# A change to a kernel

A Trainium2 kernel in Tile for eight cores. Each change is traced through the code before it is run; then its result is given, and at the end why.

## The inputs

From the reference program:

~~~python
kernel_name = 'mk_vit_tower_cls_d1_tok_img1024_r4_1e375f'
~~~

The reference program's inputs, by name, type and shape, before any split over the cores:

~~~text
x: bfloat16 [8, 512, 256, 4]
cls_tok: bfloat16 [1, 1, 256]
L0_tok_weight: bfloat16 [256, 4]
L0_tok_weighted_sum: bfloat16 [256, 256]
L0_attn_w_qkv: bfloat16 [768, 256]
L0_attn_b_qkv: bfloat16 [768]
L0_attn_w_out: bfloat16 [256, 256]
L0_attn_b_out: bfloat16 [256]
L0_ffn_W_router: bfloat16 [256, 8]
L0_ffn_W_gate: bfloat16 [8, 256, 512]
L0_ffn_b_gate: bfloat16 [8, 512]
L0_ffn_W_up: bfloat16 [8, 256, 512]
L0_ffn_b_up: bfloat16 [8, 512]
L0_ffn_W_out: bfloat16 [8, 512, 256]
L0_ffn_b_out: bfloat16 [8, 256]
~~~

## The kernel

This version passes the check below. Parts that the changes do not touch are left out, as marked.

~~~python
import numpy as np
import ml_dtypes
import concourse.bass as bass
from concourse import mybir
from concourse.libnrt import PhysicalAddress, logical_to_physical_core_id
from concourse.replica_groups import get_dma_mask_from_physical
BF = mybir.dt.bfloat16
F16 = mybir.dt.float16
U16 = mybir.dt.uint16
F32 = mybir.dt.float32
U32 = mybir.dt.uint32
I32 = mybir.dt.int32
ACT = mybir.ActivationFunctionType
OP = mybir.AluOpType
AX = mybir.AxisListType
NTOK = 513
NP = 528
NQ = 544
NG = 65
TT = 88
E = 8
HALVES = [(0, 257), (257, 271)]
NEWTON = 2
PIECES = [(0, 2), (2, 2), (4, 1), (5, 1)]
SENDS = [(0, 1), (1, 1), (2, 1), (4, 1), (3, 1), (5, 1)]
def input_shard_spec():
    return {"x": (("core_a", "core_b", "hbm"), None, None, None)}
def _consts():
    q = np.arange(128)
    ident = np.eye(128)
    blk = (q[:, None] // 16 == np.arange(8)[None, :]).astype(np.float64)
    iota8 = np.tile(np.arange(8)[None, :], (128, 1))
    d16 = (q[:, None] % 16 == np.arange(16)[None, :]).astype(np.float64)
    tri = (q[:, None] < q[None, :]).astype(np.float64)
    i128 = np.tile(q[None, :], (128, 1))
    i16 = np.tile(np.arange(16)[None, :], (128, 1))
    ct = np.tile((np.arange(8)[:, None] - np.arange(8)[None, :] + 6).reshape(1, 64), (128, 1))
    dec = np.tile(np.array([[0] + [-1] * 8]), (128, 1))
    return np.concatenate([ident, blk, iota8, d16, tri, i128, i16, ct, dec, q[:, None]], 1).astype(ml_dtypes.bfloat16)
def _consts16():
    q = np.arange(128)
    rep2 = 2.0 * (q[:, None] % 16 == q[None, :] % 16)
    itok = np.tile(1 + np.arange(NP)[None, :], (128, 1))
    tok = 1 + q[:, None] + TT * np.arange(6)[None, :]
    return np.concatenate([rep2, itok, tok], 1).astype(np.float16)
def kernel(tc, ins, outs):
    nc = tc.nc
    out = outs[0]
    pe, dve, act, pool = nc.tensor, nc.vector, nc.scalar, nc.gpsimd
    cnp = _consts()
    cdram = nc.inline_tensor(cnp, name="consts_tbl")
    cnp16 = _consts16()
    cdram16 = nc.inline_tensor(cnp16, name="consts16_tbl")
    with (
        tc.tile_pool(name="sb", bufs=1) as sb,
        tc.tile_pool(name="wk", bufs=2) as wk,
        tc.tile_pool(name="ps", bufs=4, space=bass.MemoryType.PSUM) as ps,
    ):
        def pst(name, tag="m"):
            return ps.tile([128, 512], F32, name=name, tag=tag, bufs=4 if tag == "m" else 2)
        def psb(name, tag="m"):
            return ps.tile([128, 1024], BF, name=name, tag=tag, bufs=4 if tag == "m" else 2)
        groups8 = [list(range(8))]
        mine = [sb.tile([TT, nt, 256], BF, name=f"mine{i}") for i, (t0, nt) in enumerate(SENDS)]
        with tc.manual_schedule():
            _compute(tc, nc, ins, cnp, cdram, cnp16, cdram16, sb, wk, pst, psb, mine)
        e01 = sb.tile([TT, 2, 8, 256], BF, name="every01", tag="u2")
        every = [e01[:, 0], e01[:, 1]] + [sb.tile([TT, 8, 256], BF, name=f"every{i + 2}", tag=t)[:] for i, t in enumerate(("u3", "eC", "hc", "kd"))]
# ... lines 69 to 90 left out
def _compute(tc, nc, ins, cnp, cdram, cnp16, cdram16, sb, wk, pst, psb, mine):
    pe, dve, act, pool = nc.tensor, nc.vector, nc.scalar, nc.gpsimd
    if True:
        xs = sb.tile([128, 4, 1024], BF, name="xs", tag="u2")
        xin = ins["x"].rearrange("a (t p) i d -> p (a t) (i d)", p=128)
        cst = sb.tile([128, cnp.shape[1]], BF, name="cst")
        ws = sb.tile([128, 2, 256], BF, name="ws")
        wd = sb.tile([128, 2, 4], BF, name="wd")
# ... lines 99 to 101 left out
        for t in range(2):
            pool.dma_start(out=xs[:, t, :], in_=xin[:, t, :])
        for t in range(2, 4):
            nc.sync.dma_start(out=xs[:, t, :], in_=xin[:, t, :])
# ... lines 106 to 115 left out
        clsr = sb.tile([1, 256], BF, name="clsr")
        nc.sync.dma_start(out=clsr[:], in_=ins["cls_tok"].rearrange("a b c -> (a b) c"))
        wqkv = sb.tile([128, 6, 256], BF, name="wqkv", tag="wqkv")
        nc.sync.dma_start(out=wqkv[:], in_=ins["L0_attn_w_qkv"].rearrange("(k p) c -> p k c", p=128))
        wor = sb.tile([128, 2, 256], BF, name="wor")
        nc.sync.dma_start(out=wor[:], in_=ins["L0_attn_w_out"].rearrange("(k p) c -> p k c", p=128))
        bqkv = ins["L0_attn_b_qkv"]
        bq = sb.tile([8, 32], BF, name="bq")
        nc.sync.dma_start(out=bq[:], in_=bqkv[0:256].rearrange("(h c) -> h c", c=32))
        bkv = sb.tile([16, 2, 16], BF, name="bkv")
        nc.sync.dma_start(out=bkv[:], in_=bqkv[256:768].rearrange("(t h c) -> h t c", t=2, c=16))
        bo = sb.tile([1, 256], BF, name="bo")
        nc.sync.dma_start(out=bo[:], in_=ins["L0_attn_b_out"].rearrange("(a c) -> a c", a=1))
        wr = sb.tile([128, 2, 8], BF, name="wr")
        nc.sync.dma_start(out=wr[:], in_=ins["L0_ffn_W_router"].rearrange("(k p) e -> p k e", p=128))
        bgu = sb.tile([64, 128], BF, name="bgu")
        nc.sync.dma_start(out=bgu[0:32, :], in_=ins["L0_ffn_b_gate"].rearrange("e (m p) -> (e m) p", p=128))
        nc.sync.dma_start(out=bgu[32:64, :], in_=ins["L0_ffn_b_up"].rearrange("e (m p) -> (e m) p", p=128))
        bout = sb.tile([8, 256], BF, name="bout")
        nc.sync.dma_start(out=bout[:], in_=ins["L0_ffn_b_out"][:, :])
        wg = sb.tile([128, E, 2, 512], BF, name="wg")
        wu = sb.tile([128, E, 2, 512], BF, name="wu")
        wf = sb.tile([128, E, 4, 256], BF, name="wf")
        c16 = sb.tile([128, cnp16.shape[1]], F16, name="c16")
# ... lines 140 to 143 left out
        bge = sb.tile([8, 8, 128], BF, name="bge")
# ... lines 145 to 149 left out
        warm = sb.tile([128, 512], BF, name="warm")
# ... lines 151 to 154 left out
        ones = sb.tile([128, 128], BF, name="ones")
        dve.memset(ones[:], 1.0 / 256.0)
        act.preload_act_table_set("natural_log_exp_and_others")
        eps1 = sb.tile([128, 1], F32, name="eps1")
        dve.memset(eps1[:], 1e-5)
        nones = sb.tile([128, 128], BF, name="nones")
        dve.memset(nones[:], -1.0 / 256.0)
        onesb = sb.tile([TT, 128], BF, name="onesb")
        dve.memset(onesb[:], 1.0)
        onerow = sb.tile([1, 208], BF, name="onerow")
        dve.memset(onerow[:], 1.0)
        xT = sb.tile([128, 8, NP], BF, name="xT", tag="u3")
        dve.memset(xT[:, :, 0:1], 0.0)
        dve.memset(xT[:, :, NTOK:NP], 0.0)
        hn = sb.tile([128, 2, NQ], BF, name="hn")
        dve.memset(hn[:, :, NP:NQ], 0.0)
        wo = sb.tile([128, 2, 512], BF, name="wo")
        pool.memset(wo[:], 0.0)
        for k in range(2):
            for d2 in range(2):
                pool.tensor_copy(out=wo[:, k, 128:384].rearrange("p (j e) -> p j e", e=16)[:, :, d2 * 8:d2 * 8 + 8],
                                 in_=wor[:, k, :].rearrange("p (j e) -> p j e", e=16)[:, :, d2:16:2])
        hnp = sb.tile([128, 1 + NP, 2], BF, name="hnp")
        o9 = sb.tile([TT, 9], I32, name="o9")
        h1b, hlo, sq2 = [], [], []
        one32 = sb.tile([128, 1], F32, name="one32")
        for pi, (t0, nt) in enumerate(PIECES):
            cn = nt * TT
            for nm, lst in (("h1b", h1b), ("hlo", hlo), ("sqb", sq2)):
                lst.append(sb.tile([128, 2, cn + 40], BF, name=f"{nm}{pi}"))
        def pads():
            pool.memset(hnp[:, 0:1, :], 0.0)
            pool.memset(o9[:], 0)
            pool.memset(one32[:], 1.0)
            for pi, (t0, nt) in enumerate(PIECES):
                for lst in (h1b, hlo, sq2):
                    pool.memset(lst[pi][:, :, nt * TT:nt * TT + 40], 0.0)
        dg = sb.tile([128, 2, 4, 128], BF, name="dg")
        wdf = sb.tile([128, 2, 4], F32, name="wdf")
        dve.tensor_copy(out=wdf[:], in_=wd[:])
        for d in range(4):
            dve.tensor_scalar(out=dg[:, 0, d, :], in0=ident, scalar1=wdf[:, 0, d:d + 1], scalar2=None, op0=OP.mult)
            act.mul(dg[:, 1, d, :], ident, wdf[:, 1, d:d + 1])
        wemb = sb.tile([128, 2, 4, 256], BF, name="wemb", tag="wemb")
        for oc in range(2):
            for ic in range(2):
                p = pst("wembp")
                pe.matmul(p[:, :], lhsT=ws[:, oc, ic * 128:(ic + 1) * 128], rhs=dg[:, oc].rearrange("p d o -> p (d o)"), start=True, stop=True)
                eng = act.copy if ic == 0 else dve.tensor_copy
                eng(out=wemb[:, ic, :, oc * 128:(oc + 1) * 128], in_=p[:, :].rearrange("p (d o) -> p d o", d=4))
        h32 = sb.tile([128, 2, NP], F32, name="h32")
        h16 = sb.tile([128, 2, NP], BF, name="h16")
        for t in range(4):
            p = psb("xtp")
            xv = xs[:, t, :].rearrange("p (i d) -> p i d", d=4)
            for ic in range(2):
                for d in range(4):
                    k = ic * 4 + d
                    pe.transpose(p[:, k * 128:(k + 1) * 128], xv[:, ic * 128:(ic + 1) * 128, d], ident)
            eng = act.copy if t % 2 == 1 else dve.tensor_copy
            eng(out=xT[:, :, 1 + t * 128:1 + (t + 1) * 128], in_=p[:, :].rearrange("p (k n) -> p k n", k=8))
        def embed(c0, cn, oc):
            p = pst("hp")
            for k in range(8):
                pe.matmul(p[:, 0:cn], lhsT=wemb[:, k // 4, k % 4, oc * 128:(oc + 1) * 128], rhs=xT[:, k, c0:c0 + cn],
                          start=(k == 0), stop=(k == 7 and c0 > 0), skip_group_check=True)
            if c0 == 0:
                pe.matmul(p[:, 0:1], lhsT=clsr[0:1, oc * 128:(oc + 1) * 128], rhs=onerow[:, 0:1], start=False, stop=True, skip_group_check=True)
            act.copy(out=h16[:, oc, c0:c0 + cn], in_=p[:, 0:cn])
            dve.tensor_copy(out=h32[:, oc, c0:c0 + cn], in_=p[:, 0:cn])
        def ln_var(sq, nt, tag):
            var = pst("var", tag)
            for t in range(nt):
                for oc in range(2):
                    pe.matmul(var[0:TT, t:t + 1], lhsT=sq[:, oc, t * TT:(t + 1) * TT], rhs=ones[:, 0:1], start=(oc == 0), stop=(oc == 1), skip_group_check=True)
            return var
        def rstd(var, eps, *outs):
            lv_ = wk.tile([TT, 6], F32, name="lnv")
            act.activation(lv_[:], var[0:TT, 0:6], ACT.Ln, bias=eps) if eps is not None else act.activation(lv_[:], var[0:TT, 0:6], ACT.Ln)
            for o in outs:
                act.activation(o, lv_[:], ACT.Exp, scale=-0.5)
        def ln_bcast(rs, t0, nt, tag):
            rb = pst("rb", tag)
            for t in range(nt):
                for k in range(2):
                    pe.matmul(rb[:, t * TT:(t + 1) * TT], lhsT=rs[:, k, t0 + t:t0 + t + 1].to_broadcast([TT, 128]), rhs=ident[0:TT, 0:TT], start=(k == 0), stop=(k == 1), skip_group_check=True)
            return rb[:, 0:nt * TT].unsqueeze(1).to_broadcast([128, 2, nt * TT])
        hc1 = sb.tile([128, 2, NP], F32, name="hc1", tag="hc")
        sq1 = sb.tile([128, 2, NP], BF, name="sq1", tag="sq")
        def mean1(c0, cn):
            mean = pst("mean", "t")
            for oc in range(2):
                pe.matmul(mean[:, 0:cn], lhsT=ones[:], rhs=h16[:, oc, c0:c0 + cn], start=(oc == 0), stop=(oc == 1))
            return mean
        def center1(mean, c0, cn):
            dve.tensor_tensor(out=hc1[:, :, c0:c0 + cn], in0=h32[:, :, c0:c0 + cn], in1=mean[:, 0:cn].unsqueeze(1).to_broadcast([128, 2, cn]), op=OP.subtract)
        def square1(c0, cn):
            act.activation(sq1[:, :, c0:c0 + cn], hc1[:, :, c0:c0 + cn], ACT.Square)
        sets = [(s, 128 + 16 * s) for s in range(16)] + [(16 + s, 16 * s - 128) for s in range(9, 16)]
        wsh = sb.tile([128, 23, 256], BF, name="wsh", tag="wsh")
        wpos = {sid: j for j, (sid, _) in enumerate(sets)}
        def windows(a, eng, tag="t"):
            grp = sets[a:a + 4]
            n = len(grp)
            p = psb("wop", tag)
            for j, (sid, off) in enumerate(grp):
                for oc in range(2):
                    pe.transpose(p[:, j * 256 + oc * 128:j * 256 + (oc + 1) * 128], wo[:, oc, off:off + 128], ident)
            if eng is None:
                return lambda e: e(out=wsh[:, a:a + n, :], in_=p[:, 0:n * 256].rearrange("p (s c) -> p s c", s=n))
            eng(out=wsh[:, a:a + n, :], in_=p[:, 0:n * 256].rearrange("p (s c) -> p s c", s=n))
        embed(*HALVES[0], 0)
# ... lines 267 to 271 left out
        square1(*HALVES[0])
        windows(20, act.copy, "acc")
        mb = mean1(*HALVES[1])
        center1(mb, *HALVES[1])
        square1(*HALVES[1])
        wrh = sb.tile([128, 2, 8], BF, name="wrh")
        wrl = sb.tile([128, 2, 8], BF, name="wrl")
        wrf = sb.tile([128, 2, 8], F32, name="wrf")
        def router_weights():
            p = pst("wrm", "t")
            for kc in range(2):
                pe.matmul(p[:, 0:8], lhsT=nones[:], rhs=wr[:, kc, :], start=(kc == 0), stop=(kc == 1), skip_group_check=True)
            dve.tensor_tensor(out=wrf[:], in0=p[:, 0:8].unsqueeze(1).to_broadcast([128, 2, 8]), in1=wr[:], op=OP.add)
            dve.tensor_copy(out=wrh[:], in_=wrf[:])
            dve.tensor_tensor(out=wrl[:], in0=wrf[:], in1=wrh[:], op=OP.subtract)
        wqT = sb.tile([128, 2, 256], BF, name="wqT")
        wkT = sb.tile([128, 2, 16, 2, 16], BF, name="wkT")
        wvT = sb.tile([128, 2, 16, 16], BF, name="wvT")
        wtp = []
        for kc in range(2):
# ... lines 292 to 295 left out
            if kc == 0:
                windows(0, dve.tensor_copy, "acc")
                windows(4, dve.tensor_copy, "m")
        tokf = sb.tile([TT, 6], F32, name="tokf")
        dve.tensor_copy(out=tokf[:], in_=tokv[0:TT, :])
        iopf = sb.tile([128, 1], F32, name="iopf")
        dve.tensor_copy(out=iopf[:], in_=iop)
        epsr = sb.tile([1, 12], BF, name="epsr")
        ehi = float(ml_dtypes.bfloat16(1e-5))
        dve.memset(epsr[:, 0:6], ehi)
        dve.memset(epsr[:, 6:12], 1e-5 - ehi)
        lvp = psb("lvp", "acc")
        pe.transpose(lvp[0:16, 0:16], bkv[:, 1, :], ident[0:16, 0:16])
        var1 = ln_var(sq1, 6, "acc")
        for kc, p in enumerate(wtp):
            act.copy(out=wqT[:, kc, :], in_=p[:, 0:256])
            for dup in range(2):
                act.copy(out=wkT[:, kc, :, dup, :], in_=p[:, 256:512].rearrange("c (g d) -> c g d", d=16))
            if kc == 0:
                rs1 = wk.tile([TT, 2, 6], BF, name="lnrs")
                y1 = wk.tile([TT, 6], F32, name="lny1")
                rstd(var1, eps1[0:TT, :], rs1[:, 0, :], y1[:])
                dve.tensor_tensor(out=rs1[:, 1, :], in0=y1[:], in1=rs1[:, 0, :], op=OP.subtract)
            act.copy(out=wvT[:, kc].rearrange("c d g -> c g d"), in_=p[:, 512:768].rearrange("c (g d) -> c g d", d=16))
        windows(8, act.copy, "m")
        rbb = [ln_bcast(rs1, t0, 3, "m") for t0 in (0, 3)]
        blkf = sb.tile([128, 8], F32, name="blkf")
        dve.tensor_copy(out=blkf[:], in_=blk)
        lq = sb.tile([8, 4, 32], BF, name="lq")
        dve.tensor_copy(out=lq[:], in_=bq[:].unsqueeze(1).to_broadcast([8, 4, 32]))
        lk = sb.tile([16, 8, 16], BF, name="lk")
        dve.tensor_copy(out=lk[:], in_=bkv[:, 0, :].unsqueeze(1).to_broadcast([16, 8, 16]))
        lvt = sb.tile([16, 16], BF, name="lvt")
        dve.tensor_copy(out=lvt[:], in_=lvp[0:16, 0:16])
        par16 = sb.tile([16, 2], F32, name="par16")
        dve.tensor_reduce(out=par16[:], in_=d16[0:16, :].rearrange("p (a t) -> p t a", t=2), axis=AX.X, op=OP.add)
        lv = sb.tile([16, 4, 2, 16], BF, name="lv")
        for d2 in range(2):
            dve.tensor_scalar(out=lv[:, :, d2, :], in0=lvt[:].unsqueeze(1).to_broadcast([16, 4, 16]), scalar1=par16[:, d2:d2 + 1], scalar2=None, op0=OP.mult)
            pair = sb.tile([16, 8], BF, name="pair")
        dve.tensor_tensor(out=pair[:], in0=d16[0:16, 0:16:2], in1=d16[0:16, 1:16:2], op=OP.add)
        for r, c0 in zip(rbb, (0, 3 * TT)):
            cn = 3 * TT
            dve.tensor_tensor(out=hn[:, :, c0:c0 + cn], in0=hc1[:, :, c0:c0 + cn], in1=r, op=OP.mult)
        bT = sb.tile([128, 32], F32, name="bT")
        p = pst("btp", "acc")
        pe.matmul(p[:, 0:8], lhsT=lq[:].rearrange("k a b -> k (a b)"), rhs=ident[0:8, 0:8], start=True, stop=True, skip_group_check=True)
        pe.matmul(p[:, 8:24], lhsT=lk[:].rearrange("k a b -> k (a b)"), rhs=ident[0:16, 0:16], start=True, stop=True, skip_group_check=True)
        pe.matmul(p[:, 24:32], lhsT=lv[:].rearrange("k a b c -> k (a b c)"), rhs=pair[:], start=True, stop=True, skip_group_check=True)
        dve.tensor_copy(out=bT[:], in_=p[:, 0:32])
        boT = sb.tile([128, 2], F32, name="boT")
        p = pst("bop", "acc")
        for oc in range(2):
            pe.matmul(p[:, oc:oc + 1], lhsT=bo[0:1, oc * 128:(oc + 1) * 128], rhs=onerow[:, 0:1], start=True, stop=True, skip_group_check=True)
        dve.tensor_copy(out=boT[:], in_=p[:, 0:2])
        bguT = sb.tile([128, 64], F32, name="bguT")
        p = psb("bgp", "t")
        pe.transpose(p[:, 0:64], bgu[:, :], ident[0:64, 0:64])
        act.copy(out=bguT[:], in_=p[:, 0:64])
        router_weights()
        nident = sb.tile([128, 128], BF, name="nident")
        act.mul(nident[:], ident, -1.0)
        windows(12, dve.tensor_copy, "m")
        qd = sb.tile([128, 136, 8], BF, name="qd")
        kd = sb.tile([128, 136, 16], BF, name="kd")
        vd = sb.tile([128, 130, 8], BF, name="vd")
        qx = sb.tile([128, 136, 8, 8], BF, name="qx", tag="u1")
        vx = sb.tile([128, 130, 8, 8], BF, name="vx", tag="u2")
        hv = [hn[:, kc, :].rearrange("p (a v b) -> p a v b", v=4, b=4) for kc in range(2)]
        def qkv(nheads, per, width, boff, wsel, rsel, dst, on_act):
            for i, b0 in enumerate(range(0, nheads, per)):
                nb = min(per, nheads - b0)
                p = pst("qkv")
                n = nb * width
                for hh in range(nb):
                    for kc in range(2):
                        for v in range(4):
                            pe.matmul(p[32 * v:32 * v + 32, hh * width:(hh + 1) * width], lhsT=wsel(kc, b0 + hh), rhs=rsel(kc, v),
                                      start=(kc == 0), stop=(kc == 1), skip_group_check=True, tile_position=(0, 32 * v))
                if on_act[i]:
                    for hh in range(nb):
                        act.activation(dst[:, :, b0 + hh], p[:, hh * width:(hh + 1) * width], ACT.Identity, bias=bT[:, boff + b0 + hh:boff + b0 + hh + 1])
                else:
                    dve.tensor_tensor(out=dst[:, :, b0:b0 + nb].rearrange("p g h -> p h g"), in0=p[:, 0:n].rearrange("p (h i) -> p h i", i=width),
                                      in1=bT[:, boff + b0:boff + b0 + nb].unsqueeze(2).to_broadcast([128, nb, width]), op=OP.add)
                yield
        for _ in qkv(8, 3, 136, 0, lambda kc, h: wqT[:, kc, 32 * h:32 * h + 32], lambda kc, v: hv[kc][:, :, v, :], qd, (0, 0, 0)):
            pass
        pool.tensor_scalar(out=qx[:, :, 7, :], in0=qd[:], scalar1=blkf[:, 7:8], scalar2=None, op0=OP.mult)
        for k in range(7):
            dve.tensor_scalar(out=qx[:, :, k, :], in0=qd[:], scalar1=blkf[:, k:k + 1], scalar2=None, op0=OP.mult)
        for _ in qkv(16, 3, 136, 8, lambda kc, h: wkT[:, kc, h].rearrange("c a d -> c (a d)"), lambda kc, v: hv[kc][:, :, v, :], kd, (1, 1, 1, 1, 0, 0)):
            pass
        vs = qkv(8, 3, 130, 24, lambda kc, h: wvT[:, kc, 2 * h:2 * h + 2, :].rearrange("c a d -> c (a d)"), lambda kc, v: hn[:, kc, v:v + 517:4], vd, (1, 1, 0))
        qxv = qx[:].rearrange("p g a b -> p g (a b)")
        vxv = vx[:].rearrange("p g a b -> p g (a b)")
        for oc in range(2):
            pool.tensor_scalar(out=h32[:, oc, :], in0=h32[:, oc, :], scalar1=boT[:, oc:oc + 1], scalar2=None, op0=OP.add)
        pads()
        blocks = ((0, 6), (6, 12), (12, 17))
        oall = sb.tile([128, 16, NG], BF, name="oall")
        st = [{} for _ in blocks]
        def scores(j, half):
            t0, t1 = blocks[j]
            if half == 0:
                st[j].update(s=pst("s"), m=(t1 - t0) * 4, nb=t1 - t0)
            s_ = st[j]["s"]
            for t in (range(t0, t0 + 3) if half == 0 else range(t0 + 3, t1)):
                for b in range(4):
                    for sp in range(2):
                        g = (2 * t + sp) * 4 + b
                        c = ((t - t0) * 4 + b) * 16
                        pe.matmul(s_[64 * sp:64 * sp + 64, c:c + 16], lhsT=qxv[:, g, :], rhs=kd[:, g, :], start=(t == t0 and b == 0), stop=False,
                                  skip_group_check=True, tile_position=(0, 64 * sp))
        def rowmax(j):
            m = st[j]["m"]
            mx = wk.tile([128, 24], BF, name="smx")
            dve.tensor_reduce(out=mx[:, 0:m], in_=st[j]["s"][:, 0:m * 16].rearrange("p (i g) -> p i g", g=16), axis=AX.X, op=OP.max)
            st[j]["mx"] = mx
        def expo(j):
            m, s_ = st[j]["m"], st[j]["s"]
            pe.matmul(s_[:, 0:m * 16].rearrange("p (i g) -> p i g", g=16), lhsT=nident[:], rhs=st[j]["mx"][:, 0:m].unsqueeze(2).to_broadcast([128, m, 16]), start=False, stop=True, skip_group_check=True)
            pex = wk.tile([128, 24, 16], BF, name="pex", bufs=3)
            act.activation(pex[:, 0:m], s_[:, 0:m * 16].rearrange("p (i g) -> p i g", g=16), ACT.Exp, scale=1.0 / 16.0)
            st[j]["pex"] = pex
        def sums(j):
            m, pex = st[j]["m"], st[j]["pex"]
            zs = st[j]["zs"] = wk.tile([128, 24], F32, name="zs", bufs=3)
            dve.tensor_reduce(out=zs[:, 0:m], in_=pex[:, 0:m], axis=AX.X, op=OP.add)
            dve.reciprocal(out=zs[:, 0:m], in_=zs[:, 0:m])
        def norm(j):
            m, pex, zs = st[j]["m"], st[j]["pex"], st[j]["zs"]
            pn = wk.tile([128, 24, 2, 16], BF, name="pn", bufs=3)
            dve.tensor_tensor(out=pn[:, 0:m], in0=pex[:, 0:m].unsqueeze(2).to_broadcast([128, m, 2, 16]), in1=zs[:, 0:m].unsqueeze(2).unsqueeze(3).to_broadcast([128, m, 2, 16]), op=OP.mult)
            st[j]["pn"] = pn
        def transp(j):
            nb, pn = st[j]["nb"], st[j]["pn"]
            tp = psb("tp", "t")
            for t in range(nb):
                pe.transpose(tp[:, t * 128:(t + 1) * 128], pn[:, 4 * t:4 * t + 4].rearrange("p a b c -> p (a b c)"), ident)
            pt = wk.tile([128, 6, 128], BF, name="ptile")
            act.copy(out=pt[:, 0:nb, :], in_=tp[:, 0:nb * 128].rearrange("p (t c) -> p t c", c=128))
            st[j]["pt"] = pt
        def attend(j):
            t0, t1 = blocks[j]
            pt = st[j]["pt"]
            ov = pst("ov", "acc")
            i0, i1 = 4 * t0, min(4 * t1, NG)
            for t in range(t0, t1):
                for k8 in range(8):
                    kap = 8 * t + k8
                    if kap >= 2 * NG:
                        continue
                    i, s = kap // 2, kap % 2
                    pe.matmul(ov[64 * s:64 * s + 64, (i - i0) * 16:(i - i0 + 1) * 16], lhsT=vxv[:, kap, :], rhs=pt[:, t - t0, k8 * 16:(k8 + 1) * 16],
                              start=True, stop=True, skip_group_check=True, tile_position=(0, 64 * s))
            st[j].update(ov=ov, i0=i0, i1=i1)
        def oall_copy(j):
            ov, i0, i1 = st[j]["ov"], st[j]["i0"], st[j]["i1"]
            n = min(i1, NG - 1) - i0
            dve.tensor_copy(out=oall[:, :, i0:i0 + n], in_=ov[:, 0:n * 16].rearrange("p (i h) -> p h i", h=16))
            if i0 + n < i1:
                act.mul(oall[:, :, NG - 1], ov[:, n * 16:(n + 1) * 16], blkf[:, 0:1])
        def heat(*ws):
            p = pst("heat")
            for w in ws:
                pe.matmul(p[:, 0:w], lhsT=warm[:, 0:128], rhs=warm[:, 0:w], start=True, stop=True, skip_group_check=True)
        def vxa(k):
            act.mul(vx[:, :, k, :], vd[:], blkf[:, k:k + 1])
        def vxd(k):
            dve.tensor_scalar(out=vx[:, :, k, :], in0=vd[:], scalar1=blkf[:, k:k + 1], scalar2=None, op0=OP.mult)
        next(vs)
        next(vs)
        scores(0, 0)
        scores(0, 1)
        rowmax(0)
        next(vs)
        for k in (0, 1):
            pool.tensor_scalar(out=vx[:, :, k, :], in0=vd[:], scalar1=blkf[:, k:k + 1], scalar2=None, op0=OP.mult)
        vxd(2)
        vxd(3)
        expo(0)
        scores(1, 0)
        scores(1, 1)
        vxa(5)
        sums(0)
        rowmax(1)
        norm(0)
        heat(512, 512)
        expo(1)
        vxa(6)
        vxa(7)
        scores(2, 0)
        scores(2, 1)
        sums(1)
        vxd(4)
        rowmax(2)
        heat(512, 256)
        transp(0)
        heat(512)
        norm(1)
        expo(2)
        w16 = windows(16, None, "m")
        transp(1)
        w16(act.copy)
        attend(0)
        sums(2)
        norm(2)
        heat(512)
        transp(2)
        attend(1)
        oall_copy(0)
        attend(2)
        oall_copy(1)
        oall_copy(2)
        heat(512, 512, 512)
        rows = [(t0 * TT, nt * TT) for (t0, nt) in PIECES]
        NPC = len(PIECES)
        hc2 = sb.tile([128, 2, NP], F32, name="hc2", tag="hc")
        h1f = sb.tile([128, 2, NP], F32, name="h1f", tag="u2")
        jobs = []
        for h in range(16):
            for par in range(2):
                s = (h + 8 * par) % 16
                base = 32 * h + (h + 8 * par) // 16
                jobs.append((h, par, s, base, 33 if par == 0 else 32))
                if s > 8:
                    jobs.append((h, par, 16 + s, base + 1, 32))
        ys = [None] * NPC
        def yview(pi):
            return ys[pi][:, :].rearrange("p (o n) -> p o n", o=2)[:, :, 0:rows[pi][1]]
        def cols(a, pi):
            c0, cn = rows[pi]
            return a[:, :, c0:c0 + cn]
        def body(a, pi):
            return a[pi][:, :, 0:rows[pi][1]]
        def outproj(pi):
            c0, cn = rows[pi]
            y = ys[pi] = pst("y")
            first = True
            for oc in range(2):
                yo = oc * 256
                for (h, par, sid, r0, nu) in jobs:
                    lo, hi = max(r0, c0), min(r0 + nu, c0 + cn)
                    if lo < hi:
                        a = par + 2 * (lo - r0)
                        n = hi - lo
                        pe.matmul(y[:, yo + lo - c0:yo + hi - c0], lhsT=wsh[:, wpos[sid], oc * 128:(oc + 1) * 128], rhs=oall[:, (h % 2) * 8 + h // 2, a:a + 2 * (n - 1) + 1:2],
                                  start=first, stop=False, skip_group_check=True)
                        first = False
                        yield
                if c0 + cn > NTOK:
                    pe.matmul(y[:, yo + NTOK - c0:yo + cn], lhsT=warm[0:8, 0:128], rhs=warm[0:8, 0:c0 + cn - NTOK], start=False, stop=False, skip_group_check=True)
        means = {}
        def h1v(pi):
            return cols(h1f, pi)
        def add_out(pi):
            dve.tensor_tensor(out=h1v(pi), in0=yview(pi), in1=cols(h32, pi), op=OP.add)
            act.copy(out=body(h1b, pi), in_=h1v(pi))
        def low_out(pi, eng):
            eng.tensor_tensor(out=body(hlo, pi), in0=h1v(pi), in1=body(h1b, pi), op=OP.subtract)
        def add_out_dve(pi):
            dve.tensor_tensor(out=body(h1b, pi), in0=yview(pi), in1=cols(h32, pi), op=OP.add)
            dve.tensor_tensor(out=h1v(pi), in0=yview(pi), in1=cols(h32, pi), op=OP.add)
        def mean_out(pi):
            c0, cn = rows[pi]
            m = means[pi] = pst("mean", "m")
            for kc in range(2):
                pe.matmul(m[:, 0:cn], lhsT=nones[:], rhs=h1b[pi][:, kc, 0:cn], start=(kc == 0), stop=(kc == 1), skip_group_check=True)
        def center_out(pi):
            c0, cn = rows[pi]
            dve.tensor_tensor(out=cols(hc2, pi), in0=h1v(pi), in1=means[pi][:, 0:cn].unsqueeze(1).to_broadcast([128, 2, cn]), op=OP.add)
        def center_pool(pi):
            c0, cn = rows[pi]
            ms = wk.tile([128, 176], F32, name="rbs")
            act.copy(out=ms[:, 0:cn], in_=means[pi][:, 0:cn])
            pool.tensor_tensor(out=cols(hc2, pi), in0=h1v(pi), in1=ms[:, 0:cn].unsqueeze(1).to_broadcast([128, 2, cn]), op=OP.add)
        def square_out(pi):
            act.activation(body(sq2, pi), cols(hc2, pi), ACT.Square)
        NV = [TT] * 5 + [NTOK - 5 * TT]
        mx = sb.tile([TT, 6, 8], F32, name="mx")
        ix = sb.tile([TT, 6, 8], U32, name="ix")
        oh = sb.tile([TT, 2, 6, 8], BF, name="oh")
        oht = sb.tile([TT, 2, 6, 8], F16, name="oht")
        ohm = sb.tile([TT, 2, 6, 8], F32, name="ohm")
        rf = sb.tile([TT, 2, 6], F32, name="rf")
        asl = sb.tile([TT, 2, 6, 128], F16, name="asl", tag="wemb")
        adl = sb.tile([TT, 2, 6, 128], F16, name="adl", tag="wqkv")
        zps = [None] * NPC
        lgb = []
        def logits(pi):
            nt = PIECES[pi][1]
            p = zps[pi] = pst("lg", "t" if pi < 2 else "m")[:, 0:32]
            terms = ((h1b, wrh), (h1b, wrl), (hlo, wrh))
            for j in range(nt):
                n = 0
                for a, w in terms:
                    for kc in range(2):
                        pe.matmul(p[:, j * 8:j * 8 + 8], lhsT=a[pi][:, kc, j * TT:j * TT + 128], rhs=w[:, kc, :], start=(n == 0), stop=(n == 2 * len(terms) - 1), skip_group_check=True)
                        n += 1
        def tops(pi):
            j0, nt = PIECES[pi]
            for j in range(nt):
                dve.max(out=mx[:, j0 + j, :], in_=zps[pi][0:TT, j * 8:j * 8 + 8])
        def choices(pi):
            j0, nt = PIECES[pi]
            for j in range(nt):
                dve.max_index(out=ix[:, j0 + j, :], in_max=mx[:, j0 + j, :], in_values=zps[pi][0:TT, j * 8:j * 8 + 8])
        def chosen():
            dve.tensor_tensor(out=oh[:], in0=iota8[0:TT, :].unsqueeze(1).unsqueeze(2).to_broadcast([TT, 2, 6, 8]),
                              in1=ix[:, :, 0:2].rearrange("p j k -> p k j").unsqueeze(3).to_broadcast([TT, 2, 6, 8]), op=OP.is_equal)
        cum = pst("cum", "acc")
        var = pst("var", "acc")
        cst0 = [True]
        def cmm(o, lhsT, rhs):
            pe.matmul(o, lhsT=lhsT, rhs=rhs, start=cst0[0], stop=False, skip_group_check=True)
            cst0[0] = False
        def cumsum(js):
            for j in js:
                v = NV[j]
                for k in range(2):
                    cmm(cum[:, j * 8:j * 8 + 8], tri[0:v, :], oh[0:v, k, j, :])
                if j < 5:
                    for k in range(2):
                        cmm(cum[:, (j + 1) * 8:48].rearrange("p (j e) -> p j e", e=8), onesb[:, :], oh[:, k, j:j + 1, :].to_broadcast([TT, 5 - j, 8]))
        def totals():
            n = 0
            for j in range(6):
                for k in range(2):
                    pe.matmul(var[:, 64:72], lhsT=onesb[0:NV[j], :], rhs=oh[0:NV[j], k, j, :], start=(n == 0), stop=(n == 11), skip_group_check=True)
                    n += 1
        osq = sb.tile([TT, 4, 128], F32, name="osq", tag="sq")
        def onehots_act(dst, v, between=None):
            for i, (k, j) in enumerate(((1, 2), (1, 3))):
                act.activation(osq[:, i, :], i128[0:TT, :], ACT.Square, scale=-1.0, bias=v[:, k, j:j + 1])
                if i == 0 and between is not None:
                    between()
            act.activation(dst[:, 1, 2:4, :], osq[:, 0:2, :], ACT.Relu, scale=-1.0, bias=one32[0:TT, :])
        def onehots_pool(dst, v):
            for k in range(2):
                pool.tensor_scalar(out=dst[:, k, 5, :], in0=i128[0:TT, :], scalar1=v[:, k, 5:6], scalar2=None, op0=OP.is_equal)
        def onehots(dst, v, full):
            for k, j in ((0, 0), (1, 0), (0, 2), (0, 4), (1, 4)):
                n = 1 if j == 4 and not full else 2
                dve.tensor_tensor(out=dst[:, k, j:j + n, :], in0=i128[0:TT, :].unsqueeze(1).to_broadcast([TT, n, 128]), in1=v[:, k, j:j + n].unsqueeze(2).to_broadcast([TT, n, 128]), op=OP.is_equal)
                yield
        def rank(between):
            cv = cum[0:TT, 0:48].rearrange("p (j e) -> p j e", e=8).unsqueeze(1).to_broadcast([TT, 2, 6, 8])
            tmp = wk.tile([TT, 2, 6, 8], F32, name="rtmp")
            dve.tensor_tensor(out=tmp[:], in0=cv, in1=oh[:], op=OP.mult)
            yield
            dve.tensor_reduce(out=rf[:], in_=tmp[:], axis=AX.X, op=OP.add)
            yield
            dve.tensor_tensor(out=oht[:], in0=oh[:], in1=tokf[:].unsqueeze(1).unsqueeze(3).to_broadcast([TT, 2, 6, 8]), op=OP.mult)
            yield
            onehots_act(asl, rf, between)
            onehots_pool(asl, rf)
            yield from onehots(asl, rf, False)
        stmp = sb.tile([TT, 2, 6, 9], F32, name="stmp")
        bt = sb.tile([TT, 2, 6, 8], F16, name="bt")
        btk = sb.tile([TT, 2, 6, 8], F16, name="btk")
        btw = sb.tile([TT, 2, 6, 8], F16, name="btw")
        ohw = sb.tile([TT, 2, 6, 8], F16, name="ohw")
        e9 = sb.tile([TT, 9], F32, name="e9")
        xs_ = sb.tile([128, 16], F32, name="xslot")
        wsl = sb.tile([128, 16], F32, name="wslot")
        idx = sb.tile([128, 16, 8], U16, name="idx")
        nov = sb.tile([TT, 1], I32, name="nov")
        eti = sb.tile([TT, 8], I32, name="eti")
        ohe = sb.tile([8, 8], BF, name="ohe")
        biasd = sb.tile([128, 8, 8], F32, name="biasd")
        hga = sb.tile([128, 16, 128, 2], BF, name="hga", tag="eC")
        hg = [hga[:, t] for t in range(16)]
        def slotsum(a, b, p):
            n = 0
            for j in range(6):
                for k in range(2):
                    pe.matmul(p, lhsT=a[0:NV[j], k, j, :], rhs=b[0:NV[j], k, j, :], start=(n == 0), stop=(n == 11), skip_group_check=True)
                    n += 1
        def rows_of(t0):
            pool.indirect_copy(hga[:, t0:t0 + 4].rearrange("p t n k -> p (t n) k"), hnp[:, :, :], idx[:, t0:t0 + 4, :].rearrange("p t g -> p (t g)"), i_know_this_is_slow=True)
        def indices(a, b, o, p, q):
            slotsum(a, b, p)
            xb = wk.tile([128, 8, 8], F16, name="xb")
            dve.tensor_tensor(out=xb[:], in0=p.unsqueeze(2).to_broadcast([128, 8, 8]), in1=blk.unsqueeze(1).to_broadcast([128, 8, 8]), op=OP.mult)
            yield
            pe.matmul(q, lhsT=rep2, rhs=xb[:].rearrange("p t g -> p (t g)"), start=True, stop=True, skip_group_check=True)
# ... lines 683 to 687 left out
            yield
            act.copy(out=xs_[:, o:o + 8], in_=p)
            yield
        def overflow():
            cv = cum[0:TT, 0:48].rearrange("p (j e) -> p j e", e=8).unsqueeze(1).to_broadcast([TT, 2, 6, 8])
            rk = wk.tile([TT, 2, 6], I32, name="rk")
            rlo = wk.tile([TT, 2, 6], F32, name="rlo")
            rhi = wk.tile([TT, 2, 6], I32, name="rhi")
            yi = wk.tile([TT, 8], I32, name="yi")
# ... lines 697 to 701 left out
            yield
            dve.scalar_tensor_tensor(out=rlo[:], in0=rhi[:], scalar=-128.0, in1=rf[:], op0=OP.mult, op1=OP.add)
            onehots_act(adl, rlo)
            yield
            dve.tensor_tensor_scan(out=e9[:], data0=dec9[0:TT, :], data1=o9[:], initial=7.0, op0=OP.add, op1=OP.add)
            dve.scalar_tensor_tensor(out=ohm[:], in0=cv, scalar=128.0, in1=oh[:], op0=OP.is_ge, op1=OP.mult)
            dve.tensor_tensor(out=stmp[:, :, :, 8], in0=ix[:, :, 0:2].rearrange("p j k -> p k j"), in1=rhi[:], op=OP.add)
            ad = onehots(adl, rlo, True)
            next(ad)
            dve.tensor_tensor(out=stmp[:].rearrange("p k j e -> p (k j) e")[:, :, 0:8], in0=ohm[:].rearrange("p k j e -> p (k j) e"), in1=e9[:, 0:8].unsqueeze(1).to_broadcast([TT, 12, 8]), op=OP.mult)
            next(ad)
            ts = wk.tile([TT, 2, 6], F32, name="ts")
# ... lines 714 to 716 left out
            next(ad)
            dve.tensor_tensor(out=btk[:], in0=bt[:], in1=tokf[:].unsqueeze(1).unsqueeze(3).to_broadcast([TT, 2, 6, 8]), op=OP.mult)
            next(ad)
            yield
        def spare():
            cmpt = wk.tile([TT, 8, 8], F32, name="cmpt")
            et = wk.tile([TT, 8], F32, name="et")
            dve.tensor_tensor(out=cmpt[:], in0=e9[:, 1:9].unsqueeze(1).to_broadcast([TT, 8, 8]), in1=ctab[0:TT, :].rearrange("p (t e) -> p t e", e=8), op=OP.is_le)
            yield
            dve.tensor_reduce(out=et[:], in_=cmpt[:], axis=AX.X, op=OP.add)
            yield
            dve.tensor_scalar(out=ohe[:], in0=et[0:8, :], scalar1=7.0, scalar2=iopf[0:8, :], op0=OP.min, op1=OP.is_equal)
            dve.tensor_scalar(out=eti[:], in0=et[:], scalar1=7.0, scalar2=None, op0=OP.min)
            dve.tensor_scalar(out=nov[:], in0=e9[:, 8:9], scalar1=1.0, scalar2=None, op0=OP.add)
            yield
        def bias_d():
            p = pst("bdp", "t")[:, 0:64]
            for g in range(8):
                pe.matmul(p[:, g * 8:(g + 1) * 8], lhsT=bge[:, g, :], rhs=ohe[:], start=True, stop=True, skip_group_check=True)
            act.copy(out=biasd[:].rearrange("p g t -> p (g t)"), in_=p)
        ewT = sb.tile([8, NP], BF, name="ewT")
        ow = sb.tile([TT, 6, 8], BF, name="ow")
        ow2 = sb.tile([TT, 2, 6, 8], BF, name="ow2")
        def weights(y32):
            ex = wk.tile([TT, 6, 8], F32, name="ex")
            pool.tensor_tensor(out=ex[:], in0=mx[:], in1=mx[:, :, 0:1].to_broadcast([TT, 6, 8]), op=OP.subtract)
            pool.tensor_tensor(out=ex[:], in0=ex[:], in1=y32[:].unsqueeze(2).to_broadcast([TT, 6, 8]), op=OP.mult)
            yield
            th = wk.tile([TT, 6, 8], F32, name="th")
            act.activation(th[:], ex[:], ACT.Tanh, scale=0.5)
            yield
            dn = wk.tile([TT, 6, 8], F32, name="dn")
            dve.tensor_scalar(out=dn[:], in0=th[:], scalar1=-0.5, scalar2=0.5, op0=OP.mult, op1=OP.add)
            yield
            dve.reciprocal(out=dn[:], in_=dn[:])
            dve.tensor_scalar(out=ex[:], in0=dn[:], scalar1=-1.0, scalar2=None, op0=OP.add)
            yield
            z = wk.tile([TT, 6], F32, name="z")
            dve.tensor_reduce(out=z[:], in_=ex[:], axis=AX.X, op=OP.add)
            den = wk.tile([TT, 6], F32, name="den")
            dve.scalar_tensor_tensor(out=den[:], in0=z[:], scalar=1e-8, in1=dn[:, :, 1], op0=OP.mult, op1=OP.add)
            dve.reciprocal(out=den[:], in_=den[:])
            yield
            w12 = wk.tile([TT, 2, 6], F32, name="w12")
            pool.tensor_tensor(out=w12[:], in0=ex[:, :, 0:2].rearrange("p j k -> p k j"), in1=den[:].unsqueeze(1).to_broadcast([TT, 2, 6]), op=OP.mult)
            w8 = w12[:].unsqueeze(3).to_broadcast([TT, 2, 6, 8])
            pool.tensor_tensor(out=ohw[:], in0=oh[:], in1=w8, op=OP.mult)
            pool.tensor_tensor(out=btw[:], in0=bt[:], in1=w8, op=OP.mult)
            pool.tensor_tensor(out=ow2[:], in0=oh[:], in1=w8, op=OP.mult)
            pool.tensor_tensor(out=ow[:], in0=ow2[:, 0], in1=ow2[:, 1], op=OP.add)
            yield
        def weights_pe():
            p = pst("wsp", "t")
            slotsum(asl, ohw, p[:, 0:8])
            slotsum(adl, btw, p[:, 8:16])
            act.copy(out=wsl[:], in_=p[:, 0:16])
            q = psb("ewtp", "t")
            for j in range(6):
                pe.transpose(q[0:8, j * TT:(j + 1) * TT], ow[:, j, :], ident[0:TT, 0:TT])
            act.copy(out=ewT[:], in_=q[0:8, 0:NP])
        def hnv(c0, cn):
            return hnp[:, 1 + c0:1 + c0 + cn, :].rearrange("p n k -> p k n")
        def ln2_rb(t0, nt):
            rb = pst("rb", "t")
            for t in range(nt):
                pe.matmul(rb[:, t * TT:(t + 1) * TT], lhsT=rs2[:, t0 + t:t0 + t + 1].to_broadcast([TT, 128]), rhs=ident[0:TT, 0:TT], start=True, stop=True, skip_group_check=True)
            return rb
        def ln2_hn(t0, nt):
            c0, cn = t0 * TT, nt * TT
            rb = ln2_rb(t0, nt)
            dve.tensor_tensor(out=hnv(c0, cn), in0=hc2[:, :, c0:c0 + cn], in1=rb[:, 0:cn].unsqueeze(1).to_broadcast([128, 2, cn]), op=OP.mult)
        def ln2_hn_pool(t0, nt):
            c0, cn = t0 * TT, nt * TT
            rb = ln2_rb(t0, nt)
            rbs = wk.tile([128, 176], F32, name="rbs")
            act.copy(out=rbs[:, 0:cn], in_=rb[:, 0:cn])
            pool.tensor_tensor(out=hnv(c0, cn), in0=hc2[:, :, c0:c0 + cn], in1=rbs[:, 0:cn].unsqueeze(1).to_broadcast([128, 2, cn]), op=OP.mult)
        def ln2_var():
            for i in range(2):
                pe.matmul(var[:, 0:6], lhsT=onerow[0:1, 0:128], rhs=epsr[0:1, 6 * i:6 * i + 6], start=(i == 0), stop=False, skip_group_check=True)
            for pi, (t0, nt) in enumerate(PIECES):
                for j in range(nt):
                    for oc in range(2):
                        pe.matmul(var[:, t0 + j:t0 + j + 1], lhsT=sq2[pi][:, oc, j * TT:j * TT + 128], rhs=ones[:, 0:1], start=False, stop=(oc == 1), skip_group_check=True)
        def rstd2(var):
            rstd(var, None, rs2[:], y32[:])
            yield
        def run(g, n=None):
            k = 0
            for _ in g:
                k += 1
                if n is not None and k >= n:
                    return
        def take(g, n=1):
            for _ in range(n):
                next(g, None)
        def zip_run(*gs):
            gs = list(gs)
            while gs:
                for g in list(gs):
                    try:
                        next(g)
                    except StopIteration:
                        gs.remove(g)
        dummy = []
        def warmup(n, w=512):
            if not dummy:
                dummy.append(pst("warmps"))
            for _ in range(n):
                pe.matmul(dummy[0][:, 0:w], lhsT=warm[:, 0:128], rhs=warm[:, 0:w], start=True, stop=True, skip_group_check=True)
        rs2 = wk.tile([TT, 6], BF, name="lnrs2")
        y32 = wk.tile([TT, 6], F32, name="y32")
        sld = wk.tile([1, 8], F32, name="sld")
# ... lines 830 to 836 left out
        low_out(1, dve)
        low_out(2, pool)
        run(outproj(3))
        logits(0)
# ... lines 841 to 866 left out
        def root():
            take(nr)
# ... lines 869 to 893 left out
        def load_regs():
            _, r = nc.values_load_multi_w_load_instructions(eti[0:1, 0:8], engines=[mybir.EngineType.PE], min_val=0, max_val=7,
                                                            skip_runtime_bounds_check_because="the expert index is a count of eight comparisons, clamped to 7")
            regs.extend(r)
        def load_count():
            return nc.values_load(nov[0:1, 0:1], engines=[mybir.EngineType.PE, mybir.EngineType.Activation, mybir.EngineType.DVE], min_val=0, max_val=8,
                                  skip_runtime_bounds_check_because="the count of 128-row tiles beyond one per expert is at most 8")
        eoa = sb.tile([128, 16, 256], BF, name="eoa", tag="wsh")
        sma = sb.tile([128, 16, NP], BF, name="sma", tag="u1")
# ... lines 903 to 906 left out
        def wsel(w, t, a, sl):
            if t < 8:
                return w[:, t, a, sl]
            return w[:, bass.ds(regs[t - 8], 1), a, sl].rearrange("p a b -> p (a b)")
        def bias(t, g):
            if t < 8:
                c = (g // 4) * 32 + t * 4 + g % 4
                return bguT[:, c:c + 1]
            return biasd[:, g, t - 8:t - 7]
        ndown = [0]
        eopof = {}
        def down_mm(t):
            for mc in range(4):
                pe.matmul(eopof[t][:, 0:256], lhsT=hus[t][:, mc, :], rhs=wsel(wf, t, mc, slice(0, 256)), start=(mc == 0), stop=(mc == 3), skip_group_check=True)
                yield
        def down_bank(t):
            eopof[t] = eops[ndown[0] % len(eops)]
            ndown[0] += 1
            return down_mm(t)
        def down_act(t):
            act.copy(out=eo[t], in_=eopof[t][:, 0:256])
        def down(t):
            run(down_bank(t))
            down_act(t)
        def spread(t, eng):
            eng.tensor_scalar(out=sm[t], in0=itok, scalar1=xs_[:, t:t + 1], scalar2=wsl[:, t:t + 1], op0=OP.is_equal, op1=OP.mult)
        def bank(name):
            return pst(name, "m")
        def gates_mm(t):
            p = sgs[t]
            for mc in range(4):
                for kc in range(2):
                    pe.matmul(p[:, mc * 128:(mc + 1) * 128], lhsT=wsel(wg, t, kc, slice(mc * 128, (mc + 1) * 128)), rhs=hg[t][:, :, kc], start=(kc == 0), stop=(kc == 1), skip_group_check=True)
                    yield
        def gates(t):
            sgs[t] = bank("pg")
            return gates_mm(t)
        def gates_act(t):
            p = sgs[t]
            sg = sgs[t] = wk.tile([128, 4, 128], BF, name="sg", bufs=4)
            for mc in range(4):
                act.activation(sg[:, mc, :], p[:, mc * 128:(mc + 1) * 128], ACT.Silu, bias=bias(t, mc))
        def ups_mm(t):
            p = hus[t]
            for mc in range(4):
                for kc in range(2):
                    pe.matmul(p[:, mc * 128:(mc + 1) * 128], lhsT=wsel(wu, t, kc, slice(mc * 128, (mc + 1) * 128)), rhs=hg[t][:, :, kc], start=(kc == 0), stop=(kc == 1), skip_group_check=True)
                    yield
        def ups(t):
            hus[t] = bank("pu")
            return ups_mm(t)
        def ups_dve(t):
            p = hus[t]
            hu = hus[t] = wk.tile([128, 4, 128], BF, name="hu", bufs=6)
            for mc in range(4):
                dve.scalar_tensor_tensor(out=hu[:, mc, :], in0=p[:, mc * 128:(mc + 1) * 128], scalar=bias(t, 4 + mc), in1=sgs[t][:, mc, :], op0=OP.add, op1=OP.mult)
                yield
        accs = []
        srow = [(t0 * TT, nt * TT) for (t0, nt) in SENDS]
        NSD = len(SENDS)
        def hview(pi):
            t0, nt = SENDS[pi]
            q = max(i for i in range(NPC) if PIECES[i][0] <= t0)
            lo = (t0 - PIECES[q][0]) * TT
            return h1b[q][:, :, lo:lo + nt * TT]
        def pieces(a, dc):
            return a[:, :].rearrange("p (h n) -> p h n", n=256)[:, :, dc * TT:(dc + 1) * TT]
        def last_rows():
            return accs[2][0:NTOK - 5 * TT, 256:384]
# ... lines 976 to 988 left out
        def acc_bias():
            accs.extend([pst("acc0", "t"), pst("acc1", "t")])
            for b in range(2):
                accumulate(b, bout, ewT[:, :], True)
            yield
            accs.append(eops.pop(0))
            accumulate(2, bout, ewT[:, :], True)
            pe.matmul(last_rows(), lhsT=hview(5)[:, 1, 0:NTOK - 5 * TT], rhs=ident, start=False, stop=False, skip_group_check=True)
        def scols(pi):
            c0, cn = srow[pi]
            return c0, min(cn, NTOK - c0)
        def accv(pi, dc):
            n = scols(pi)[1]
            a, o = (accs[0], 432) if pi == 5 else (accs[pi % 3], 256 * (pi // 3) + dc * TT)
            return a[:, o:o + n]
        def combine_all(t):
            for b in range(3):
                accumulate(b, eo[t], sm[t], False)
        def combine_mm(pi, t, dc):
            c0, n = scols(pi)
            pe.matmul(accv(pi, dc), lhsT=eo[t][:, dc * 128:(dc + 1) * 128], rhs=sm[t][:, c0:c0 + n], start=False, stop=False, skip_group_check=True)
        def combine(pi):
# ... lines 1011 to 1015 left out
            fo = wk.tile([128, 2, 176], BF, name="fo")
# ... lines 1017 to 1020 left out
            for dc in range(2):
                pe.transpose(p[0:n, dc * 128:(dc + 1) * 128], fo[:, dc, 0:n], ident)
            act.copy(out=mine[pi][:, 0, :], in_=p[0:n, 0:256])
            yield
        def combine_last(pi):
            c0, n = scols(pi)
            fo = wk.tile([128, 2, 176], BF, name="fo")
# ... lines 1028 to 1032 left out
            for i, t in enumerate(CORDER):
                pe.matmul(last_rows(), lhsT=sm[t][:, c0:c0 + n], rhs=eo[t][:, 128:256], start=False, stop=False, skip_group_check=True)
                if i == 9:
                    p = psb("fot", "m")
                    pe.transpose(p[0:n, 0:128], fo[:, 0, 0:n], ident)
                    act.copy(out=mine[pi][0:n, 0, 0:128], in_=p[0:n, 0:128])
                yield
            act.copy(out=mine[pi][0:n, 0, 128:256], in_=last_rows())
        eops = [pst("eop0", "acc"), pst("eop1", "acc")]
        U = [(0, 1), (2, 3), (4, 8), (5, 9), (6, 10), (7, 11)]
        CORDER = [0, 1, 2, 3, 8, 4, 9, 5, 10, 6, 7, 11]
        def noop():
            pass
# ... lines 1046 to 1097 left out
        def spread_dve():
            if sq:
                spread(sq.pop(0), dve)
        def spread2():
            spread_dve()
            spread_dve()
        def wm():
            weights_pe()
            for t in CORDER[:4]:
                spread(t, pool)
            rows_of(12)
        pair(U[2], U[1], dv=(lambda: take(wts, 3), noop, noop))
        pair(U[3], U[2], mid=wm, dv=(noop, noop, spread_dve))
        novr = load_count()
# ... lines 1112 to 1117 left out
        def extra(u):
            pair(u, None)
            for t in u:
                spread(t, dve)
                down(t)
            for t in u:
                combine_all(t)
# ... lines 1125 to 1138 left out
~~~

## The check

Each version is built for the chip and then run in the instruction-level simulator with its race detector on. The run must end, and the outputs must be finite and agree with the reference within bounds. A version can fail by a data race, a semaphore race, a deadlock, NaN or inf, wrong values, a read of memory that it has not written, or a refusal by the build. The simulator fills memory that was never written with NaN and refuses most reads of bytes that still belong to an earlier tile. Tile gives a tile its slot at its first write; tiles of one tag take their slots in the order in which the code first writes them, while other ready work may be reordered; a deadlock over slots is found when the kernel is built. The race detector takes semaphore waits and drains, with what follows from them, as order. Queue order serves between TensorE's matmuls and transposes, except in the row-tile case below; on another engine it does not order a compute instruction's write after an earlier compute instruction's read, whatever the distance. It also counts as data races, when nothing orders them, two engines on one PSUM bank and 32-partition quadrant, reads included; two matmuls from different row tiles of one tiling mode into one bank and quadrant; and two Pool instructions in which different Q7 cores both read or both write the same 16 partitions, the cores being counted from each operand's start partition. A wait on an engine's compute instruction covers its earlier compute instructions. Most reads of SBUF or PSUM bytes last written under another tensor's name are refused, padding included.

## Change 1, to the kernel above

~~~diff
--- before.py
+++ after.py
@@ -418,10 +418,12 @@
             pex = wk.tile([128, 24, 16], BF, name="pex", bufs=3)
             act.activation(pex[:, 0:m], s_[:, 0:m * 16].rearrange("p (i g) -> p i g", g=16), ACT.Exp, scale=1.0 / 16.0)
             st[j]["pex"] = pex
-        def sums(j):
+        def sums(j, between=None):
             m, pex = st[j]["m"], st[j]["pex"]
             zs = st[j]["zs"] = wk.tile([128, 24], F32, name="zs", bufs=3)
             dve.tensor_reduce(out=zs[:, 0:m], in_=pex[:, 0:m], axis=AX.X, op=OP.add)
+            if between is not None:
+                between()
             dve.reciprocal(out=zs[:, 0:m], in_=zs[:, 0:m])
         def norm(j):
             m, pex, zs = st[j]["m"], st[j]["pex"], st[j]["zs"]
@@ -470,39 +472,38 @@
         scores(0, 1)
         rowmax(0)
         next(vs)
-        for k in (0, 1):
-            pool.tensor_scalar(out=vx[:, :, k, :], in0=vd[:], scalar1=blkf[:, k:k + 1], scalar2=None, op0=OP.mult)
+        heat(512)
+        pool.tensor_scalar(out=vx[:, :, 0, :], in0=vd[:], scalar1=blkf[:, 0:1], scalar2=None, op0=OP.mult)
         vxd(2)
         vxd(3)
         expo(0)
         scores(1, 0)
         scores(1, 1)
         vxa(5)
+        rowmax(1)
         sums(0)
-        rowmax(1)
         norm(0)
-        heat(512, 512)
+        heat(512, 256)
         expo(1)
         vxa(6)
-        vxa(7)
         scores(2, 0)
         scores(2, 1)
-        sums(1)
-        vxd(4)
         rowmax(2)
-        heat(512, 256)
+        heat(512)
         transp(0)
+        sums(1, lambda: vxd(4))
+        norm(1)
+        heat(256)
+        expo(2)
+        vxa(7)
+        w16 = windows(16, None, "m")
         heat(512)
-        norm(1)
-        expo(2)
-        w16 = windows(16, None, "m")
         transp(1)
+        attend(0)
+        sums(2, lambda: vxd(1))
+        norm(2)
+        transp(2)
         w16(act.copy)
-        attend(0)
-        sums(2)
-        norm(2)
-        heat(512)
-        transp(2)
         attend(1)
         oall_copy(0)
         attend(2)
~~~

### Trace

1. The diff, hunk by hunk.
 - `sums(j, between=None)`: a callback may run on `dve` between `tensor_reduce` into `zs` and `reciprocal`.
 - The pool loop `for k in (0, 1)` becomes one pool write of `vx[:, :, 0, :]`; a `heat(512)` (tag "m") goes before it.
 - `rowmax(1)` moves ahead of `sums(0)` (tiles `smx`, `zs`); the first heat shrinks to (512, 256).
 - `vxa(7)` moves from after `expo(1)` to after `expo(2)`.
 - `sums(1)` moves after `transp(0)` and takes `vxd(4)` as its callback; the heats change around it.
 - `windows(16, None, "m")` now has a heat between it and `transp(1)`; `w16(act.copy)` moves after `transp(2)`.
 - `sums(2)` takes `vxd(1)` as its callback, after `attend(0)`. One `heat(512)` before `transp(2)` goes.

2. The callback in `sums`. `vxd(4)` and `vxd(1)` read `vd` and `blkf` and write `vx`; `reciprocal` reads and writes `zs`. The bytes are disjoint, and the reciprocal still follows the reduce on the same tile, so its dependency is on `zs` as before. The operands of `vxd` are unchanged: SBUF, `[128,1]` F32 scalar, start partition 0. Closed.

3. `rowmax(1)` before `sums(0)`. `smx` has 2 slots: j=0 in the first, j=1 in the second, j=2 in the first again. `rowmax(2)` is written after `expo(0)`, the last reader of mx0, so the reuse has its release earlier in program order. `rowmax(1)` reads bank s1, written by `scores(1, 0)` and `scores(1, 1)` just above. `zs`, `pex` and `pn` have 3 slots for 3 blocks. `expo(1)` reads `st[1]["mx"]`, set by then. Closed.

4. The tag "m", 4 slots. First writes from the V projection on: qkv0, qkv1, s0, qkv2, heatA (new), s1, heatB, s2, heatC, heatD (256), wop, heatE, then the last heat. Does any first write need a slot whose last reader comes later in program order? Taken as a rotation by four: heatA takes qkv0, read by its own activations; s1 takes qkv1; heatB takes s0, last read in `expo(0)`, which precedes it; s2 takes qkv2; heatC takes heatA; heatD takes s1, last read in `expo(1)`, earlier; wop takes heatB; heatE takes s2, last read in `expo(2)`, earlier; the last heat takes heatC. wop is held until `w16(act.copy)`, and the first reuse of its slot comes long after that. No cycle follows from the printed order.

5. Tags "t" and "acc". tp0, tp1, tp2 in order, each copied by `act.copy` in its own `transp`; tp2 follows the copy of tp0. `ptile` has 2 slots: pt2 takes pt0, whose reader `attend(0)` is above `transp(2)`. ov0, ov1, ov2: ov2 takes ov0, read by `oall_copy(0)`, which stands before `attend(2)`. Nothing is stuck.

6. Order of `pn`: `norm(1)` comes before `transp(1)`, and after `sums(1)`; `norm(2)` after `sums(2)` and before `transp(2)`. `transp(0)` needs `norm(0)`, which is above. `expo(2)` needs `rowmax(2)`, above. `wsh` windows 16 to 19 are written before `outproj`, the reader. These all hold.

7. The eight columns of `vx`. Needed by `attend`: `lhsT=vxv[:, kap, :]`, where `vxv=vx[:].rearrange("p g a b -> p g (a b)")`, so each matmul reads all 64 elements of row kap, that is all k from 0 to 7. Writers in the new program order:
 - k=0: pool, after the last `next(vs)`.
 - k=2, k=3: `vxd(2)`, `vxd(3)`.
 - k=5: `vxa(5)` after `scores(1, 1)`.
 - k=6: `vxa(6)` after `expo(1)`.
 - k=4: `vxd(4)` inside `sums(1)`.
 - k=7: `vxa(7)` after `expo(2)`.
 - k=1: only `vxd(1)`, inside `sums(2, lambda: vxd(1))`.

8. Is k=1 written before its first reader? The new sequence reads `transp(1)`, `attend(0)`, `sums(2, lambda: vxd(1))`, `norm(2)`, `transp(2)`. `attend(0)` runs its matmuls at once, with t from 0 to 5 and kap from 0 to 47. First trip: kap=0, i=0, s=0, reads `vxv[:, 0, :]`, elements 0 to 63, of which elements 8 to 15 are `vx[:, 0, 1, :]`. At that point in the program no instruction has written those elements under the name vx. The removed pool loop was the one that wrote them ahead of it. A middle trip, kap=20, and the last, kap=47, meet the same gap. `vxd(1)` is traced later, so a dependency from it to `attend(0)` is a write after a read: it makes the write wait for the matmul, not the reverse.

9. What lies in those bytes? `vx` is [128, 130, 8, 8] BF with tag "u2", 130·64·2 = 16640 bytes per partition. The earlier tile of that tag is `xs`, [128, 4, 1024] BF, 8192 bytes, filled by the four DMA loads. Row kap sits at bytes 128·kap to 128·kap+127, and its k=1 part at 128·kap+16 to +31. For kap=47 this is 6032 to 6047, below 8192. On the shared slot, every k=1 byte `attend(0)` reads is thus one last written as `xs`. The check refuses most reads of bytes last written under another tensor's name.

10. Could reordering save it? `with tc.manual_schedule()` encloses `_compute`, and the tracking of accesses is from program order in any case; the matmul's data dependencies are on the earlier writes of k=0, 2 to 7. With the later write of k=1 ordered after the read, no legal schedule puts it first. Could a left-out line write `vx`? `vx` is created after the omitted setup parts, and every line from its creation to `attend(0)` is printed. No other writer exists.

11. The remaining blocks: `attend(1)` and `attend(2)` come after `sums(2)`, so their k=1 rows are written. The Trainium skill describes the PE array as multiplying every stationary row into the sums, so the stale columns would feed output partitions 8 to 15 of each 64 even if the read were allowed.

12. Weighing. The rotation of "m", the moved `rowmax(1)` and the callback in `sums` close. The certain fault is the read in `attend(0)` of `vx[:, :, 1, :]` before `vxd(1)`, on every schedule; the stale bytes belong to `xs`. Wrong values would be the later consequence if the read went through, but the refusal comes first. The forecast is a failure at the first matmul of `attend(0)` by a read of another tile's data.

Verdict before the run: it reads memory that it has not written, or goes out of bounds (chance of passing: 3 in 100).

### Result

The version read memory that it had not written, or went out of bounds.

~~~text
concourse.bass_interp.WorkerFailure: Worker process crashed during simulation: 1 (exit code 1), 2 (exit code 1), 3 (exit code 1), 4 (exit code 1), 5 (exit code 1), 6 (exit code 1), 7 (exit code 1), 8 (exit code 1)
Worker 1 raised RuntimeError: Attempt to read data for sbuf tensor vx_495 (id: 89) accessed memory that's potentially conflicting with
- xs_111 (line 94, id: 12)
(The other workers' errors are in this exception's `raised`, and on stderr.)
~~~

## Trying a fix

Steps 8 and 9 found it: the message's vx_495 is the tensor that `attend(0)` reads, and xs_111 (line 94) is the earlier tile of tag "u2". `vxd(1)` must be traced before `attend(0)`; exchanging two lines does that and keeps it inside `sums(2)`.

~~~diff
--- before.py
+++ after.py
@@ -500,6 +500,6 @@
         heat(512)
         transp(1)
+        sums(2, lambda: vxd(1))
         attend(0)
-        sums(2, lambda: vxd(1))
         norm(2)
         transp(2)
~~~

With the exchange all eight columns of `vx` have a writer before `attend(0)`, so its matmuls wait for `vxd(1)`. `sums(2)` needs only `expo(2)`, traced earlier, so no cycle arises. No tile is added; `zs` still has three slots, and the first writes of tags "m", "t" and "acc" keep their order. A second fault hidden behind the first read remains possible, since the first run ended early, but the printed order shows none. Chance of passing: 93 in 100.

The patched version passed the check.

The pass confirms that the two exchanged lines cure the fault; the patched version was not run on a chip. "`sums(2)` needs only `expo(2)`" is too narrow: its callback also reads `vd` and `blkf`, both written earlier. Given up is `attend(0)` running before the reduce of block 2, which `vxd(1)` follows on `dve`. Passing `vxd(1)` to `sums(0)` or `sums(1)` would place the write earlier still.

## Why change 1 failed

The deciding rule, refusing bytes last written under another tensor's name, is the check's. Before the change the loop `for k in (0, 1)` protected these lines: it filled k=1 on `pool` ahead of every reader.

A chip would be harmed too (not run): the matmul would take stale `xs` values as weights, and the later write waits for that read, so the outputs would be wrong.

The trace in hindsight. The cause was reached: step 8 decided it, by finding `vxd(1)` written after `attend(0)`, and step 9 named the earlier owner that the message later printed. The message bears out step 9, and the pass of the patched version, which only puts `sums(2)` with its `vxd(1)` before `attend(0)`, bears out step 8.

Step 4's slots recount: a rotation by four over its own list gives heatA (fifth) qkv0, s1 (sixth) qkv1 and heatB (seventh) s0, as the step says. The list starts "from the V projection on", and earlier "m" tiles are not counted, so it shows relative order only.

Step 9's numbers recount: 47·128+16 = 6032, to 6047, below 8192. Step 10 holds as well: every line from the creation of `vx` to `attend(0)` is printed, and none of them writes k=1. Step 6's `wsh` remark rests on printed order alone.

To carry over. When a change moves one slice's write among several that a later instruction reads whole, list every slice's writer against the first reader's place in the code, and note which earlier tile of that tag, if any, still owns the bytes.
